# A change to a kernel

A Trainium2 kernel in Tile for eight cores. Each change is traced through the code before it is run; then its result is given, and at the end why.

## The inputs

From the reference program:

~~~python
kernel_name = 'mk_adj_resnorm_d2_adj_r2_fb0e44'
_drawn_inputs = setup_float32
def setup_float32(seed: int=0):
    np.random.seed(seed)
    _w = jnp.asarray
    def _rec_inputs():
        import jax
        import jax.numpy as jnp
        _gk = jax.random.key(0)
        x = -0.0002928 + 1 * jax.random.normal(jax.random.fold_in(_gk, 1), (32, 256, 256), jnp.float32)
        _w = (1.0 + jnp.arange(256, dtype=jnp.float32)) ** (-0.5)
        _w = _w / _w.mean()
        _pij = jnp.clip(0.015625 * _w[:, None] * _w[None, :], 0.0, 1.0)
        _a = jax.random.uniform(jax.random.fold_in(_gk, 2), (32, 256, 256)) < _pij
        _a = jnp.logical_or(_a, jnp.swapaxes(_a, -1, -2))
        _a = jnp.logical_or(_a, jnp.eye(256, dtype=bool))
        _af = _a.astype(jnp.float32)
        _af = _af * jax.random.uniform(jax.random.fold_in(_gk, 3), (32, 256, 256), jnp.float32, 0.05, 1)
        adj = _af
        return (x, adj)
    x, adj = _rec_inputs()
    def _L0_gnn_setup():
        import jax, jax.numpy as jnp
        import numpy as np
        B, N, DIN, DOUT, K = (4, 1024, 256, 256, 3)
        key = jax.random.key(0)
        ks = jax.random.split(key, 8)
        X = jax.random.normal(ks[0], (B, N, DIN), dtype=jnp.float32)
        A = jax.random.uniform(ks[1], (B, N, N), dtype=jnp.float32)
        Wv = jax.random.normal(ks[2], (DIN, DOUT), dtype=jnp.float32) * 0.02
        bv = jax.random.normal(ks[3], (DOUT,), dtype=jnp.float32) * 0.02
        aw = jax.random.normal(ks[4], (2 * DOUT, 1), dtype=jnp.float32) * 0.05
        ab = jax.random.normal(ks[5], (1,), dtype=jnp.float32) * 0.05
        Wk = jax.random.normal(ks[6], (K, DIN, DOUT), dtype=jnp.float32) * 0.02
        bk = jax.random.normal(ks[7], (K, DOUT), dtype=jnp.float32) * 0.02
        return {'X': X, 'A': A, 'Wv': Wv, 'bv': bv, 'aw': aw, 'ab': ab, 'Wk': Wk, 'bk': bk}
    _L0_gnn_all = _L0_gnn_setup()
    _L0_gnn_in = {k: v for k, v in _L0_gnn_all.items() if k in ('Wv', 'bv', 'aw', 'ab', 'Wk', 'bk')}
    del _L0_gnn_all
    def _L1_gnn_setup():
        import jax, jax.numpy as jnp
        import numpy as np
        EPS = 1e-06
        key = jax.random.key(0)
        k1, k2, k3 = jax.random.split(key, 3)
        B, N, F, O = (8, 2048, 256, 256)
        x = jax.random.normal(k1, (B, N, F), dtype=jnp.float32)
        adj = jax.random.uniform(k2, (B, N, N), dtype=jnp.float32)
        W = jax.random.normal(k3, (O, 2 * F), dtype=jnp.float32) * (1.0 / np.sqrt(2 * F))
        return {'x': x, 'adj': adj, 'W': W}
    _L1_gnn_all = _L1_gnn_setup()
    _L1_gnn_in = {k: v for k, v in _L1_gnn_all.items() if k in ('W',)}
    del _L1_gnn_all
    return {'x': x, 'adj': adj, 'L0_gnn_Wv': _L0_gnn_in['Wv'], 'L0_gnn_bv': _L0_gnn_in['bv'], 'L0_gnn_aw': _L0_gnn_in['aw'], 'L0_gnn_ab': _L0_gnn_in['ab'], 'L0_gnn_Wk': _L0_gnn_in['Wk'], 'L0_gnn_bk': _L0_gnn_in['bk'], 'L1_gnn_W': _L1_gnn_in['W']}
def setup_float32(seed=0):
    import zlib
    import numpy as np
    out = dict(_drawn_inputs(seed))
    spreads = {}
    factors = {'L0_gnn_Wv': 3.249, 'L0_gnn_bv': 8.0, 'L0_gnn_aw': 3.373}
    for name, (base, spread) in spreads.items():
        noise = np.random.default_rng([zlib.crc32(name.encode()), seed]).standard_normal(out[name].shape)
        drawn = base * np.exp(spread * noise) if base else spread * noise
        out[name] = jnp.asarray(drawn.astype(out[name].dtype))
    for name, factor in factors.items():
        out[name] = (out[name] * factor).astype(out[name].dtype)
    return out
def setup_inputs():
    return {k: jnp.asarray(v).astype(jnp.bfloat16) for k, v in setup_float32(0).items()}
~~~

## The kernel

This version passes the check below.

~~~python
from concourse import bass, mybir
from concourse.libnrt import PhysicalAddress, logical_to_physical_core_id
from concourse.replica_groups import get_dma_mask_from_physical
BF = mybir.dt.bfloat16
F32 = mybir.dt.float32
ACT = mybir.ActivationFunctionType
ALU = mybir.AluOpType
G = 4
N = 256
D = 256
def input_shard_spec():
    b = (("core_a", "core_b", "hbm"), None, None)
    return {"x": b, "adj": b}
def setup(nc, cp, wp, ps, ins, st):
    ident = cp.tile([128, 128], BF, name="ident")
    nc.gpsimd.memset(ident[:], 0.0)
    nc.gpsimd.affine_select(
        out=ident[:], in_=ident[:], compare_op=ALU.not_equal, fill=1.0, base=0,
        pattern=[[-1, 128]], channel_multiplier=1,
    )
    ones = cp.tile([128, 128], BF, name="ones")
    nc.vector.memset(ones[:], 1.0)
    mhalf = cp.tile([128, 2], F32, name="mhalf")
    nc.gpsimd.memset(mhalf[:], -0.5)
    wv = cp.tile([128, 2, 256], BF, name="wv")
    awb = cp.tile([128, 2, 256], BF, name="awb")
    bvb = cp.tile([128, 256], BF, name="bvb")
    abb = cp.tile([128, 1], BF, name="abb")
    wk = cp.tile([128, 3, 2, 256], BF, name="wk")
    bk = cp.tile([3, 256], BF, name="bk")
    w1 = cp.tile([128, 2, 512], BF, name="w1")
    nc.sync.dma_start(out=wv[:], in_=ins["L0_gnn_Wv"].rearrange("(k p) o -> p k o", p=128))
    aw = ins["L0_gnn_aw"].rearrange("(h o) one -> one h o", h=2)
    nc.gpsimd.dma_start(out=awb[:], in_=aw.broadcast_to([128, 2, 256]))
    nc.gpsimd.dma_start(out=bvb[:], in_=ins["L0_gnn_bv"].rearrange("(one o) -> one o", one=1).broadcast_to([128, 256]))
    nc.gpsimd.dma_start(out=abb[:], in_=ins["L0_gnn_ab"].rearrange("(one o) -> one o", one=1).broadcast_to([128, 1]))
    nc.scalar.dma_start(out=wk[:], in_=ins["L0_gnn_Wk"].rearrange("n (k p) o -> p n k o", p=128))
    nc.gpsimd.dma_start(out=bk[:], in_=ins["L0_gnn_bk"][:, :])
    nc.scalar.dma_start(out=w1[:], in_=ins["L1_gnn_W"].rearrange("(k p) f -> p k f", p=128))
    junk = cp.tile([128, 256], F32, name="junk")
    wa = cp.tile([128, 2, 2], F32, name="wa")
    for h in range(2):
        for k in range(2):
            nc.vector.tensor_tensor_reduce(
                out=junk[:], in0=wv[:, k, :], in1=awb[:, h, :], scale=1.0, scalar=0.0,
                op0=ALU.mult, op1=ALU.add, accum_out=wa[:, k, h:h + 1])
    wsj = cp.tile([128, 2, 1], BF, name="wsj")
    nc.vector.tensor_copy(out=wsj[:], in_=wa[:, :, 0:1])
    wsi = cp.tile([128, 2, 128], BF, name="wsi")
    for k in range(2):
        nc.vector.tensor_scalar(out=wsi[:, k, :], in0=ones[:], scalar1=wa[:, k, 1:2], scalar2=None, op0=ALU.mult)
    aws = cp.tile([128, 256], F32, name="aws")
    nc.vector.tensor_tensor(out=aws[:], in0=awb[:, 0, :], in1=awb[:, 1, :], op=ALU.add)
    c0 = cp.tile([128, 1], F32, name="c0")
    nc.vector.tensor_tensor_reduce(out=junk[:], in0=bvb[:], in1=aws[:], scale=1.0, scalar=0.0,
                                   op0=ALU.mult, op1=ALU.add, accum_out=c0[:])
    cc = cp.tile([128, 1], F32, name="cc")
    nc.vector.tensor_tensor(out=cc[:], in0=c0[:], in1=abb[:], op=ALU.add)
    wt = cp.tile([128, 2, 2, 256], BF, name="wt")
    for h in range(2):
        tp = ps.tile([128, 1024], BF, name="tp", tag="ps")
        for k in range(2):
            for o in range(2):
                nc.tensor.transpose(tp[:, k * 256 + o * 128:k * 256 + o * 128 + 128],
                                    w1[:, o, h * 256 + k * 128:h * 256 + k * 128 + 128], ident[:])
        nc.vector.tensor_copy(out=wt[:, h, :, :], in_=tp[:, 0:512].rearrange("p (k o) -> p k o", k=2))
    st.update(ident=ident, ones=ones, mhalf=mhalf, wk=wk, bk=bk, wt=wt, wsj=wsj, wsi=wsi, cc=cc)
def rstd(nc, wp, st, acc, eps, name):
    v = wp.tile([128, 2], F32, name=name + "v", tag=name + "v")
    if isinstance(eps, float):
        nc.gpsimd.tensor_scalar(out=v[:], in0=acc[:], scalar1=1.0 / D, scalar2=eps, op0=ALU.mult, op1=ALU.add)
    else:
        nc.vector.scalar_tensor_tensor(out=v[:], in0=acc[:], scalar=1.0 / D, in1=eps[:], op0=ALU.mult, op1=ALU.add)
    r = wp.tile([128, 2], F32, name=name, tag=name)
    nc.gpsimd.tensor_tensor(out=r[:], in0=v[:], in1=st["mhalf"][:], op=ALU.pow)
    return r
def graph(nc, wp, ps, st, x, a, out):
    ident, ones, wk, bk, wt = (st[k] for k in ("ident", "ones", "wk", "bk", "wt"))
    def T(shape, dt, name):
        return wp.tile(shape, dt, name=name, tag=name)
    def P(name, dt=F32):
        return ps.tile([128, 512 if dt == F32 else 1024], dt, name=name, tag="ps")
    mm = nc.tensor.matmul
    tp = P("tp", BF)
    for src, base in ((x, 0), (a, 512)):
        for k in range(2):
            for t in range(2):
                nc.tensor.transpose(tp[:, base + k * 256 + t * 128:base + k * 256 + t * 128 + 128],
                                    src[:, t, k * 128:k * 128 + 128], ident[:])
    xat = T([128, 2, 2, 256], BF, "xat")
    nc.vector.tensor_copy(out=xat[:], in_=tp[:].rearrange("p (m k o) -> p m k o", m=2, k=2))
    xt, at = xat[:, 0], xat[:, 1]
    pe = P("pe")
    for k in range(2):
        mm(pe[:, 0:256], lhsT=st["wsi"][:, k, :], rhs=xt[:, k, :], start=k == 0, stop=k == 1)
    for t in range(2):
        for k in range(2):
            mm(pe[:, 256 + t:257 + t], lhsT=xt[:, k, t * 128:t * 128 + 128], rhs=st["wsj"][:, k, :], start=k == 0, stop=k == 1)
    for t in range(2):
        for k in range(2):
            mm(pe[:, 258 + t:259 + t], lhsT=at[:, k, t * 128:t * 128 + 128], rhs=ones[:, 0:1], start=k == 0, stop=k == 1)
    sj = T([128, 2], F32, "sj")
    nc.vector.tensor_scalar(out=sj[:], in0=pe[:, 256:258], scalar1=st["cc"][:], scalar2=None, op0=ALU.add)
    dg = T([128, 2], F32, "dg")
    nc.vector.tensor_scalar(out=dg[:], in0=pe[:, 258:260], scalar1=1e-6, scalar2=None, op0=ALU.max)
    ed = T([128, 2], F32, "ed")
    nc.vector.scalar_tensor_tensor(out=ed[:], in0=dg[:], scalar=1e-5, in1=dg[:], op0=ALU.mult, op1=ALU.mult)
    s2 = T([128, 2], F32, "s2")
    nc.vector.tensor_scalar(out=s2[:], in0=sj[:], scalar1=0.2, scalar2=None, op0=ALU.mult)
    e1 = T([128, 2, 256], BF, "e1")
    e2 = T([128, 2, 256], BF, "e2")
    for t in range(2):
        nc.scalar.activation(out=e1[:, t, :], in_=pe[:, 0:256], func=ACT.Exp, bias=sj[:, t:t + 1], scale=1.0)
        nc.scalar.activation(out=e2[:, t, :], in_=pe[:, 0:256], func=ACT.Exp, bias=s2[:, t:t + 1], scale=0.2)
    ex = T([128, 2, 256], BF, "ex")
    nc.vector.tensor_tensor(out=ex[:], in0=e1[:], in1=e2[:], op=ALU.max)
    al = T([128, 2, 256], BF, "al")
    nc.vector.tensor_tensor(out=al[:], in0=ex[:], in1=at, op=ALU.mult)
    pr = P("pr")
    for t in range(2):
        for k in range(2):
            mm(pr[:, 256 + t:257 + t], lhsT=al[:, k, t * 128:t * 128 + 128], rhs=ones[:, 0:1], start=k == 0, stop=k == 1)
    sp = T([128, 2], F32, "sp")
    nc.vector.tensor_scalar(out=sp[:], in0=pr[:, 256:258], scalar1=1e-12, scalar2=None, op0=ALU.add)
    rs = T([128, 2], F32, "rs")
    nc.vector.reciprocal(out=rs[:], in_=sp[:])
    dr = T([128, 2, 128], BF, "dr")
    for t in range(2):
        nc.vector.tensor_scalar(out=dr[:, t, :], in0=ident[:], scalar1=rs[:, t:t + 1], scalar2=None, op0=ALU.mult)
    mm(pr[:, 0:256], lhsT=ones[:], rhs=dr[:].rearrange("p t i -> p (t i)"), start=True, stop=True)
    tt = T([128, 2, 256], BF, "tt")
    nc.vector.tensor_tensor(out=tt[:], in0=al[:], in1=pr[:, 0:256].rearrange("p (one i) -> p one i", one=1).broadcast_to([128, 2, 256]), op=ALU.mult)
    p1 = P("p1")
    for f in range(2):
        for k in range(2):
            mm(p1[:, f * 256:f * 256 + 256], lhsT=x[:, k, f * 128:f * 128 + 128], rhs=tt[:, k, :], start=k == 0, stop=k == 1)
    r1 = T([128, 2, 256], BF, "r1")
    nc.scalar.copy(out=r1[:], in_=p1[:].rearrange("p (f i) -> p f i", f=2))
    pu = P("pu")
    for t in range(2):
        for k in range(2):
            mm(pu[:, t * 256:t * 256 + 256], lhsT=xt[:, k, t * 128:t * 128 + 128], rhs=wk[:, 1, k, :], start=k == 0, stop=False)
        for k in range(2):
            mm(pu[:, t * 256:t * 256 + 256], lhsT=r1[:, k, t * 128:t * 128 + 128], rhs=wk[:, 2, k, :], start=False, stop=k == 1)
    u = T([128, 2, 256], BF, "u")
    nc.scalar.copy(out=u[:], in_=pu[:].rearrange("p (f i) -> p f i", f=2))
    ph = P("ph")
    for t in range(2):
        o = ph[:, t * 256:t * 256 + 256]
        for k in range(2):
            mm(o, lhsT=xt[:, k, t * 128:t * 128 + 128], rhs=wk[:, 0, k, :], start=k == 0, stop=False)
        mm(o, lhsT=ones[0:3, :], rhs=bk[:], start=False, stop=False)
        for k in range(2):
            mm(o, lhsT=tt[:, k, t * 128:t * 128 + 128], rhs=u[:, k, :], start=False, stop=k == 1)
    def norm_stats(p, res, name):
        z = T([128, 2, 256], BF, name + "z")
        sm = T([128, 2], F32, name + "s")
        for t in range(2):
            nc.vector.scalar_tensor_tensor(out=z[:, t, :], in0=p[:, t * 256:t * 256 + 256], scalar=0.0, in1=res[:, t, :],
                                           op0=ALU.max, op1=ALU.add, accum_out=sm[:, t:t + 1])
        nm = T([128, 2], F32, name + "m")
        nc.vector.tensor_scalar(out=nm[:], in0=sm[:], scalar1=-1.0 / D, scalar2=None, op0=ALU.mult)
        jk = T([128, 256], BF, name + "j")
        va = T([128, 2], F32, name + "q")
        for t in range(2):
            nc.scalar.activation(out=jk[:], in_=z[:, t, :], func=ACT.Square, bias=nm[:, t:t + 1], scale=1.0, accum_out=va[:, t:t + 1])
        return z, nm, va
    z, nm, va = norm_stats(ph, x, "a")
    rz = rstd(nc, wp, st, va, 1e-5, "rz")
    x1 = T([128, 2, 256], BF, "x1")
    xd = T([128, 2, 256], BF, "xd")
    rd = T([128, 2], F32, "rd")
    nc.vector.tensor_tensor(out=rd[:], in0=rz[:], in1=dg[:], op=ALU.mult)
    for t in range(2):
        nc.vector.tensor_scalar(out=xd[:, t, :], in0=z[:, t, :], scalar1=nm[:, t:t + 1], scalar2=rd[:, t:t + 1], op0=ALU.add, op1=ALU.mult)
        nc.vector.tensor_scalar(out=x1[:, t, :], in0=z[:, t, :], scalar1=nm[:, t:t + 1], scalar2=rz[:, t:t + 1], op0=ALU.add, op1=ALU.mult)
    pq = P("pq", BF)
    for k in range(2):
        for t in range(2):
            nc.tensor.transpose(pq[:, k * 256 + t * 128:k * 256 + t * 128 + 128], xd[:, t, k * 128:k * 128 + 128], ident[:])
    xdt = T([128, 2, 256], BF, "xdt")
    nc.scalar.copy(out=xdt[:], in_=pq[:, 0:512].rearrange("p (f i) -> p f i", f=2))
    p2 = P("p2")
    for f in range(2):
        for k in range(2):
            mm(p2[:, f * 256:f * 256 + 256], lhsT=x1[:, k, f * 128:f * 128 + 128], rhs=at[:, k, :], start=k == 0, stop=k == 1)
    ax = T([128, 2, 256], BF, "ax")
    nc.scalar.copy(out=ax[:], in_=p2[:].rearrange("p (f i) -> p f i", f=2))
    po = P("po")
    for t in range(2):
        o = po[:, t * 256:t * 256 + 256]
        for k in range(2):
            mm(o, lhsT=xdt[:, k, t * 128:t * 128 + 128], rhs=wt[:, 0, k, :], start=k == 0, stop=False)
        for k in range(2):
            mm(o, lhsT=ax[:, k, t * 128:t * 128 + 128], rhs=wt[:, 1, k, :], start=False, stop=k == 1)
    y, nm2, va2 = norm_stats(po, xd, "b")
    ry = rstd(nc, wp, st, va2, ed, "ry")
    for t in range(2):
        nc.vector.tensor_scalar(out=out[:, t, :], in0=y[:, t, :], scalar1=nm2[:, t:t + 1], scalar2=ry[:, t:t + 1], op0=ALU.add, op1=ALU.mult)
def kernel(tc, ins, outs):
    nc = tc.nc
    out = outs[0]
    with tc.sbuf_pool(name="const", bufs=1) as cp, tc.sbuf_pool(name="work", bufs=2) as wp, \
            tc.psum_pool(name="ps", bufs=8) as ps:
        xs, As = [], []
        for g in range(G):
            x = cp.tile([128, 2, 256], BF, name=f"x{g}")
            a = cp.tile([128, 2, 256], BF, name=f"a{g}")
            nc.sync.dma_start(out=x[:], in_=ins["x"][g].rearrange("(t p) d -> p t d", p=128))
            nc.sync.dma_start(out=a[:], in_=ins["adj"][g].rearrange("(t p) d -> p t d", p=128))
            xs.append(x)
            As.append(a)
        st = {}
        setup(nc, cp, wp, ps, ins, st)
        every = [cp.tile([128, 8, 2, 256], BF, name=f"ev{g}") for g in range(G)]
        with tc.collective(replica_groups=[list(range(8))], shared_outs=[e[:] for e in every], sems=G) as cc:
            for g in range(G):
                graph(nc, wp, ps, st, xs[g], As[g], every[g][:, 0])
                gather(tc, cc, cc.sems[g], every[g], out.rearrange("(r g) (t p) d -> g p r t d", r=8, p=128)[g])
def route(arm):
    node = arm.node_id_4
    first = arm.logical - arm.logical % 8
    phys = [logical_to_physical_core_id(first + r, node) for r in range(8)]
    masks = [get_dma_mask_from_physical(p, phys[0]) for p in phys]
    return arm.logical % 8, PhysicalAddress.from_phys(phys[0], node), masks
def gather(tc, cc, sem, every, out):
    nc = tc.nc
    for arm in tc.SwitchCoreId([mybir.EngineType.Pool, mybir.EngineType.SP], n=128):
        me, pa, masks = route(arm)
        if me == 0:
            cc.wait_entry_barrier(synchronizes=[every[:, 1]])
            cc.wait_inc(sem, sum(m.bit_count() for m in masks[1:]), acquire=[every[:]])
            for t in range(2):
                nc.sync.dma_start(out=out[:, :, t, :], in_=every[:, :, t, :])
        else:
            cc.remote_dma(every[:, me], every[:, 0], remote_sem=sem, pid=pa.pnc, routing_id=pa.rid, dma_engine_mask=masks[me])
~~~

## The check

Each version is built for the chip and then run in the instruction-level simulator with its race detector on. The run must end, and the outputs must be finite and agree with the reference within bounds. A version can fail by a data race, a semaphore race, a deadlock, NaN or inf, wrong values, a read of memory that it has not written, or a refusal by the build. The simulator fills memory that was never written with NaN and refuses most reads of bytes that still belong to an earlier tile. Tile gives a tile its slot at its first write; tiles of one tag take their slots in the order in which the code first writes them, while other ready work may be reordered; a deadlock over slots is found when the kernel is built.

## Change 1, to the kernel above

~~~diff
--- before.py
+++ after.py
@@ -5,230 +5,377 @@
 F32 = mybir.dt.float32
 ACT = mybir.ActivationFunctionType
 ALU = mybir.AluOpType
+ENG = mybir.EngineType
 G = 4
 N = 256
 D = 256
+HOP = 130
+STAGGER = 2500
 def input_shard_spec():
     b = (("core_a", "core_b", "hbm"), None, None)
     return {"x": b, "adj": b}
-def setup(nc, cp, wp, ps, ins, st):
-    ident = cp.tile([128, 128], BF, name="ident")
+class Plan:
+    def __init__(self):
+        self.ops = []
+        self.writer, self.readers, self.avail = {}, {}, {}
+    def add(self, g, eng, dur, fn, reads=(), writes=()):
+        i = len(self.ops)
+        deps, t0 = set(), 0
+        for r in reads:
+            if r in self.writer:
+                deps.add(self.writer[r])
+            t0 = max(t0, self.avail.get(r, 0))
+        for w in writes:
+            deps.update(self.readers.get(w, ()))
+            if w in self.writer:
+                deps.add(self.writer[w])
+        for r in reads:
+            self.readers.setdefault(r, []).append(i)
+        for w in writes:
+            self.writer[w] = i
+            self.readers[w] = []
+        deps.discard(i)
+        self.ops.append((g, eng, dur, fn, sorted(deps), t0))
+    def run(self):
+        ops = self.ops
+        n = len(ops)
+        tail = [0] * n
+        succ = [[] for _ in range(n)]
+        for i, o in enumerate(ops):
+            for d in o[4]:
+                succ[d].append(i)
+        for i in reversed(range(n)):
+            o = ops[i]
+            tail[i] = o[2] + max([tail[s] + (HOP if ops[s][1] != o[1] else 0) for s in succ[i]], default=0)
+        left = [len(o[4]) for o in ops]
+        ready = [o[5] for o in ops]
+        free = {}
+        cand = [i for i in range(n) if not left[i]]
+        done = 0
+        while cand:
+            best = None
+            for i in cand:
+                g, eng = ops[i][0], ops[i][1]
+                s = max(free.get(eng, 0), ready[i])
+                key = (s, -(tail[i] - g * STAGGER))
+                if best is None or key < best[0]:
+                    best = (key, i)
+            i = best[1]
+            cand.remove(i)
+            g, eng, dur, fn, _, _ = ops[i]
+            s = best[0][0]
+            free[eng] = s + dur
+            fn()
+            for j in succ[i]:
+                ready[j] = max(ready[j], s + dur + (HOP if ops[j][1] != eng else 0))
+                left[j] -= 1
+                if not left[j]:
+                    cand.append(j)
+            done = max(done, s + dur)
+        return done
+def kernel_ops(nc, plan, cp, ps, st, xs, As, outs):
+    add = plan.add
+    P_, A_, V_, L_ = "pe", "act", "dve", "pool"
+    mm = nc.tensor.matmul
+    ident, ones, mhalf, wk, bkp, wt, wsj, wsi, cc = (
+        st[k] for k in ("ident", "ones", "mhalf", "wk", "bkp", "wt", "wsj", "wsi", "cc"))
+    wv, awb, bvb, abb, w1 = (st[k] for k in ("wv", "awb", "bvb", "abb", "w1"))
+    def MM(n):
+        return int(n * 0.5)
+    junk = cp.tile([128, 256], F32, name="junk")
+    wa = cp.tile([128, 2, 2], F32, name="wa")
+    for h in (1, 0):
+        for k in range(2):
+            add(-2, V_, 335, lambda h=h, k=k: nc.vector.tensor_tensor_reduce(
+                out=junk[:], in0=wv[:, k, :], in1=awb[:, h, :], scale=1.0, scalar=0.0,
+                op0=ALU.mult, op1=ALU.add, accum_out=wa[:, k, h:h + 1]), ["wv", "awb"], [f"wa{h}{k}"])
+    for k in range(2):
+        add(-2, V_, 160, lambda k=k: nc.vector.tensor_scalar(
+            out=wsi[:, k, :], in0=ones[:], scalar1=wa[:, k, 1:2], scalar2=None, op0=ALU.mult),
+            [f"wa1{k}", "ones"], [f"wsi{k}"])
+    add(-2, V_, 75, lambda: nc.vector.tensor_copy(out=wsj[:], in_=wa[:, :, 0:1]), ["wa00", "wa01"], ["wsj"])
+    aws = cp.tile([128, 256], F32, name="aws")
+    c0 = cp.tile([128, 1], F32, name="c0")
+    add(-2, L_, 550, lambda: nc.gpsimd.tensor_tensor(out=aws[:], in0=awb[:, 0, :], in1=awb[:, 1, :], op=ALU.add), ["awb"], ["aws"])
+    add(-2, V_, 335, lambda: nc.vector.tensor_tensor_reduce(
+        out=junk[:], in0=bvb[:], in1=aws[:], scale=1.0, scalar=0.0,
+        op0=ALU.mult, op1=ALU.add, accum_out=c0[:]), ["bvb", "aws"], ["c0"])
+    add(-2, V_, 75, lambda: nc.vector.tensor_tensor(out=cc[:], in0=c0[:], in1=abb[:], op=ALU.add), ["c0", "abb"], ["cc"])
+    slot = [0] * G
+    def bank(g, dt=F32):
+        s = slot[g] % 2
+        slot[g] += 1
+        return ps.tile([128, 512 if dt == F32 else 1024], dt, name=f"b{g}{s}", tag=f"b{g}{s}"), f"b{g}{s}"
+    def weights_t(g):
+        for h in range(2):
+            box = {}
+            s = slot[g] % 2
+            slot[g] += 1
+            key = f"b{g}{s}"
+            def tr(h=h, s=s, box=box):
+                box["t"] = ps.tile([128, 1024], BF, name=f"b{g}{s}", tag=f"b{g}{s}")
+                for k in range(2):
+                    for o in range(2):
+                        nc.tensor.transpose(box["t"][:, k * 256 + o * 128:k * 256 + o * 128 + 128],
+                                            w1[:, o, h * 256 + k * 128:h * 256 + k * 128 + 128], ident[:])
+            add(g, P_, MM(512), tr, ["w1", "ident"], [key])
+            add(g, V_, 331, lambda h=h, box=box: nc.vector.tensor_copy(
+                out=wt[:, h, :, :], in_=box["t"][:, 0:512].rearrange("p (k o) -> p k o", k=2)), [key], [f"wt{h}"])
+    def graph(g, x, a, out):
+        nx, na = f"x{g}", f"a{g}"
+        def T(shape, dt, name):
+            return cp.tile(shape, dt, name=f"{name}_{g}")
+        def K(s):
+            return f"{s}_{g}"
+        def alloc(dt=F32):
+            s = slot[g] % 2
+            slot[g] += 1
+            box = []
+            def get():
+                if not box:
+                    box.append(ps.tile([128, 512 if dt == F32 else 1024], dt, name=f"b{g}{s}", tag=f"b{g}{s}"))
+                return box[0]
+            return get, f"b{g}{s}"
+        tp, ktp = alloc(BF)
+        def transp(src, base):
+            for k in range(2):
+                for t in range(2):
+                    nc.tensor.transpose(tp()[:, base + k * 256 + t * 128:base + k * 256 + t * 128 + 128],
+                                        src[:, t, k * 128:k * 128 + 128], ident[:])
+        add(g, P_, MM(512), lambda: transp(x, 0), [nx, "ident"], [ktp])
+        add(g, P_, MM(512), lambda: transp(a, 512), [na, "ident"], [ktp])
+        xat = T([128, 2, 2, 256], BF, "xat")
+        add(g, V_, 598, lambda: nc.vector.tensor_copy(out=xat[:], in_=tp()[:].rearrange("p (m k o) -> p m k o", m=2, k=2)),
+            [ktp], [K("xat")])
+        xt, at = xat[:, 0], xat[:, 1]
+        pe, kpe = alloc()
+        def fpe():
+            for k in range(2):
+                mm(pe()[:, 0:256], lhsT=wsi[:, k, :], rhs=xt[:, k, :], start=k == 0, stop=k == 1)
+            for t in range(2):
+                for k in range(2):
+                    mm(pe()[:, 256 + t:257 + t], lhsT=xt[:, k, t * 128:t * 128 + 128], rhs=wsj[:, k, :], start=k == 0, stop=k == 1)
+            for t in range(2):
+                for k in range(2):
+                    mm(pe()[:, 258 + t:259 + t], lhsT=at[:, k, t * 128:t * 128 + 128], rhs=ones[:, 0:1], start=k == 0, stop=k == 1)
+        add(g, P_, MM(512) + 216, fpe, [K("xat"), "wsi0", "wsi1", "wsj", "ones"], [kpe])
+        sj = T([128, 2], F32, "sj")
+        dg = T([128, 2], F32, "dg")
+        ed = T([128, 2], F32, "ed")
+        s2 = T([128, 2], F32, "s2")
+        add(g, V_, 75, lambda: nc.vector.tensor_scalar(out=sj[:], in0=pe()[:, 256:258], scalar1=cc[:], scalar2=None, op0=ALU.add),
+            [kpe, "cc"], [K("sj")])
+        add(g, V_, 75, lambda: nc.vector.tensor_scalar(out=s2[:], in0=sj[:], scalar1=0.2, scalar2=None, op0=ALU.mult),
+            [K("sj")], [K("s2")])
+        add(g, V_, 75, lambda: nc.vector.tensor_scalar(out=dg[:], in0=pe()[:, 258:260], scalar1=1e-6, scalar2=None, op0=ALU.max),
+            [kpe], [K("dg")])
+        add(g, V_, 75, lambda: nc.vector.scalar_tensor_tensor(out=ed[:], in0=dg[:], scalar=1e-5, in1=dg[:], op0=ALU.mult, op1=ALU.mult),
+            [K("dg")], [K("ed")])
+        e1 = T([128, 2, 256], BF, "e1")
+        e2 = T([128, 2, 256], BF, "e2")
+        for t in range(2):
+            add(g, A_, 358, lambda t=t: nc.scalar.activation(out=e1[:, t, :], in_=pe()[:, 0:256], func=ACT.Exp, bias=sj[:, t:t + 1], scale=1.0),
+                [kpe, K("sj")], [K(f"e1{t}")])
+            add(g, A_, 358, lambda t=t: nc.scalar.activation(out=e2[:, t, :], in_=pe()[:, 0:256], func=ACT.Exp, bias=s2[:, t:t + 1], scale=0.2),
+                [kpe, K("s2")], [K(f"e2{t}")])
+        ex = T([128, 2, 256], BF, "ex")
+        add(g, V_, 335, lambda: nc.vector.tensor_tensor(out=ex[:], in0=e1[:], in1=e2[:], op=ALU.max),
+            [K("e10"), K("e11"), K("e20"), K("e21")], [K("ex")])
+        al = T([128, 2, 256], BF, "al")
+        add(g, V_, 335, lambda: nc.vector.tensor_tensor(out=al[:], in0=ex[:], in1=at, op=ALU.mult), [K("ex"), K("xat")], [K("al")])
+        pr, kpr = alloc()
+        def fs():
+            for t in range(2):
+                for k in range(2):
+                    mm(pr()[:, 256 + t:257 + t], lhsT=al[:, k, t * 128:t * 128 + 128], rhs=ones[:, 0:1], start=k == 0, stop=k == 1)
+        add(g, P_, 108, fs, [K("al"), "ones"], [kpr])
+        sp = T([128, 2], F32, "sp")
+        rs = T([128, 2], F32, "rs")
+        dr = T([128, 2, 128], BF, "dr")
+        add(g, V_, 75, lambda: nc.vector.tensor_scalar(out=sp[:], in0=pr()[:, 256:258], scalar1=1e-12, scalar2=None, op0=ALU.add),
+            [kpr], [K("sp")])
+        add(g, V_, 85, lambda: nc.vector.reciprocal(out=rs[:], in_=sp[:]), [K("sp")], [K("rs")])
+        for t in range(2):
+            add(g, V_, 160, lambda t=t: nc.vector.tensor_scalar(out=dr[:, t, :], in0=ident[:], scalar1=rs[:, t:t + 1], scalar2=None, op0=ALU.mult),
+                [K("rs"), "ident"], [K(f"dr{t}")])
+        add(g, P_, MM(256), lambda: mm(pr()[:, 0:256], lhsT=ones[:], rhs=dr[:].rearrange("p t i -> p (t i)"), start=True, stop=True),
+            [K("dr0"), K("dr1")], [kpr])
+        tt = T([128, 2, 256], BF, "tt")
+        add(g, V_, 602, lambda: nc.vector.tensor_tensor(
+            out=tt[:], in0=al[:], in1=pr()[:, 0:256].rearrange("p (one i) -> p one i", one=1).broadcast_to([128, 2, 256]), op=ALU.mult),
+            [kpr, K("al")], [K("tt")])
+        p1, kp1 = alloc()
+        def fp1(f):
+            for k in range(2):
+                mm(p1()[:, f * 256:f * 256 + 256], lhsT=x[:, k, f * 128:f * 128 + 128], rhs=tt[:, k, :], start=k == 0, stop=k == 1)
+        for f in range(2):
+            add(g, P_, MM(512), lambda f=f: fp1(f), [K("tt"), nx], [kp1])
+        r1 = T([128, 2, 256], BF, "r1")
+        add(g, A_, 478, lambda: nc.scalar.copy(out=r1[:], in_=p1()[:].rearrange("p (f i) -> p f i", f=2)), [kp1], [K("r1")])
+        pu, kpu = alloc()
+        def proj(p, lhs, w, t, start, stop):
+            for k in range(2):
+                mm(p()[:, t * 256:t * 256 + 256], lhsT=lhs[:, k, t * 128:t * 128 + 128], rhs=w[:, k, :],
+                   start=start and k == 0, stop=stop and k == 1)
+        def fpu(t):
+            proj(pu, xt, wk[:, 1], t, True, False)
+            proj(pu, r1, wk[:, 2], t, False, True)
+        for t in range(2):
+            add(g, P_, MM(1024), lambda t=t: fpu(t), [K("xat"), K("r1"), "wk1", "wk2"], [kpu])
+        u = T([128, 2, 256], BF, "u")
+        add(g, A_, 478, lambda: nc.scalar.copy(out=u[:], in_=pu()[:].rearrange("p (f i) -> p f i", f=2)), [kpu], [K("u")])
+        ph, kph = alloc()
+        def fph(t):
+            o = ph()[:, t * 256:t * 256 + 256]
+            proj(ph, xt, wk[:, 0], t, True, False)
+            mm(o, lhsT=ones[:], rhs=bkp[:], start=False, stop=False)
+            proj(ph, tt, u, t, False, True)
+        for t in range(2):
+            add(g, P_, MM(1280), lambda t=t: fph(t), [K("xat"), K("tt"), K("u"), "wk0", "bkp"], [kph])
+        def norm_stats(p, kp, res, kres, c):
+            z = T([128, 2, 256], BF, c + "z")
+            sm = T([128, 2], F32, c + "s")
+            nm = T([128, 2], F32, c + "m")
+            jk = T([128, 2, 256], BF, c + "j")
+            va = T([128, 2], F32, c + "q")
+            for t in range(2):
+                add(g, V_, 335, lambda t=t: nc.vector.scalar_tensor_tensor(
+                    out=z[:, t, :], in0=p()[:, t * 256:t * 256 + 256], scalar=0.0, in1=res[:, t, :],
+                    op0=ALU.max, op1=ALU.add, accum_out=sm[:, t:t + 1]), [kp] + kres, [K(c + f"z{t}")])
+            add(g, V_, 75, lambda: nc.vector.tensor_scalar(out=nm[:], in0=sm[:], scalar1=-1.0 / D, scalar2=None, op0=ALU.mult),
+                [K(c + "z0"), K(c + "z1")], [K(c + "nm")])
+            for t in range(2):
+                add(g, A_, 492, lambda t=t: nc.scalar.activation(
+                    out=jk[:, t, :], in_=z[:, t, :], func=ACT.Square, bias=nm[:, t:t + 1], scale=1.0, accum_out=va[:, t:t + 1]),
+                    [K(c + f"z{t}"), K(c + "nm")], [K(c + f"va{t}")])
+            return z, nm, va
+        def rstd(va, c, eps):
+            v = T([128, 2], F32, c + "v")
+            r = T([128, 2], F32, c + "r")
+            kva = [K(c + "va0"), K(c + "va1")]
+            if isinstance(eps, float):
+                add(g, V_, 75, lambda: nc.vector.tensor_scalar(out=v[:], in0=va[:], scalar1=1.0 / D, scalar2=eps, op0=ALU.mult, op1=ALU.add),
+                    kva, [K(c + "v")])
+            else:
+                add(g, V_, 75, lambda: nc.vector.scalar_tensor_tensor(out=v[:], in0=va[:], scalar=1.0 / D, in1=eps[:], op0=ALU.mult, op1=ALU.add),
+                    kva + [K("ed")], [K(c + "v")])
+            add(g, L_, 664, lambda: nc.gpsimd.tensor_tensor(out=r[:], in0=v[:], in1=mhalf[:], op=ALU.pow), [K(c + "v"), "mhalf"], [K(c + "r")])
+            return r
+        z, nm, va = norm_stats(ph, kph, x, [nx], "a")
+        rz = rstd(va, "a", 1e-5)
+        x1 = T([128, 2, 256], BF, "x1")
+        xd = T([128, 2, 256], BF, "xd")
+        for t in range(2):
+            add(g, V_, 256, lambda t=t: nc.vector.tensor_scalar(out=x1[:, t, :], in0=z[:, t, :], scalar1=nm[:, t:t + 1], scalar2=rz[:, t:t + 1], op0=ALU.add, op1=ALU.mult),
+                [K(f"az{t}"), K("ar"), K("anm")], [K(f"x1{t}")])
+        rd = T([128, 2], F32, "rd")
+        add(g, V_, 75, lambda: nc.vector.tensor_tensor(out=rd[:], in0=rz[:], in1=dg[:], op=ALU.mult), [K("ar"), K("dg")], [K("rd")])
+        for t in range(2):
+            add(g, L_, 455, lambda t=t: nc.gpsimd.tensor_scalar(out=xd[:, t, :], in0=z[:, t, :], scalar1=nm[:, t:t + 1], scalar2=rd[:, t:t + 1], op0=ALU.add, op1=ALU.mult),
+                [K(f"az{t}"), K("rd"), K("anm")], [K(f"xd{t}")])
+        p2, kp2 = alloc()
+        pq, kpq = alloc(BF)
+        def fp2(f):
+            for k in range(2):
+                mm(p2()[:, f * 256:f * 256 + 256], lhsT=x1[:, k, f * 128:f * 128 + 128], rhs=at[:, k, :], start=k == 0, stop=k == 1)
+        for f in range(2):
+            add(g, P_, MM(512), lambda f=f: fp2(f), [K("x10"), K("x11"), K("xat")], [kp2])
+        ax = T([128, 2, 256], BF, "ax")
+        add(g, A_, 478, lambda: nc.scalar.copy(out=ax[:], in_=p2()[:].rearrange("p (f i) -> p f i", f=2)), [kp2], [K("ax")])
+        def fpq(t):
+            for k in range(2):
+                nc.tensor.transpose(pq()[:, k * 256 + t * 128:k * 256 + t * 128 + 128], xd[:, t, k * 128:k * 128 + 128], ident[:])
+        for t in range(2):
+            add(g, P_, MM(256), lambda t=t: fpq(t), [K(f"xd{t}"), "ident"], [kpq])
+        xdt = T([128, 2, 256], BF, "xdt")
+        add(g, A_, 478, lambda: nc.scalar.copy(out=xdt[:], in_=pq()[:, 0:512].rearrange("p (f i) -> p f i", f=2)), [kpq], [K("xdt")])
+        po, kpo = alloc()
+        def fpo(t):
+            proj(po, ax, wt[:, 1], t, True, False)
+            proj(po, xdt, wt[:, 0], t, False, True)
+        for t in range(2):
+            add(g, P_, MM(1024), lambda t=t: fpo(t), [K("xdt"), K("ax"), "wt0", "wt1"], [kpo])
+        y, nm2, va2 = norm_stats(po, kpo, xd, [K("xd0"), K("xd1")], "b")
+        ry = rstd(va2, "b", ed)
+        for t in range(2):
+            add(g, V_, 256, lambda t=t: nc.vector.tensor_scalar(out=out[:, t, :], in0=y[:, t, :], scalar1=nm2[:, t:t + 1], scalar2=ry[:, t:t + 1], op0=ALU.add, op1=ALU.mult),
+                [K(f"bz{t}"), K("br"), K("bnm")], [K(f"o{t}")])
+    for g in range(G):
+        if g == G - 1:
+            weights_t(g)
+        graph(g, xs[g], As[g], outs[g])
+def kernel(tc, ins, outs):
+    nc = tc.nc
+    out = outs[0].rearrange("(r g) (t p) d -> g p r t d", r=8, p=128)
+    with tc.sbuf_pool(name="const", bufs=1) as cp, tc.psum_pool(name="ps", bufs=1) as ps:
+        every = [cp.tile([128, 8, 2, 256], BF, name=f"ev{g}") for g in range(G)]
+        xs = [cp.tile([128, 2, 256], BF, name=f"x{g}") for g in range(G)]
+        As = [cp.tile([128, 2, 256], BF, name=f"a{g}") for g in range(G)]
+        st = {k: cp.tile(s, d, name=k) for k, s, d in (
+            ("ident", [128, 128], BF), ("ones", [128, 128], BF), ("mhalf", [128, 2], F32),
+            ("wv", [128, 2, 256], BF), ("awb", [128, 2, 256], BF), ("bvb", [128, 256], BF), ("abb", [128, 1], BF),
+            ("wk", [128, 3, 2, 256], BF), ("bkp", [128, 256], BF), ("w1", [128, 2, 512], BF),
+            ("wt", [128, 2, 2, 256], BF), ("wsj", [128, 2, 1], BF), ("wsi", [128, 2, 128], BF), ("cc", [128, 1], F32))}
+        engs = {ENG.PE, ENG.Activation, ENG.DVE, ENG.Pool, ENG.SP}
+        with tc.collective(replica_groups=[list(range(8))], shared_outs=[e[:] for e in every], sems=G) as cc, \
+                tc.manual_schedule(engines=engs):
+            plan = Plan()
+            load(nc, plan, ins, st, xs, As)
+            kernel_ops(nc, plan, cp, ps, st, xs, As, [e[:, 0] for e in every])
+            for g in range(G):
+                plan.add(g, "pool", 1000, lambda g=g: gather(tc, cc, cc.sems[g], every[g], out[g], g == 0), [f"o0_{g}", f"o1_{g}"], [])
+            print("plan", plan.run())
+def load(nc, plan, ins, st, xs, As):
+    nc.vector.memset(st["ones"][:], 1.0)
+    nc.vector.memset(st["bkp"][:], 0.0)
+    ident = st["ident"]
     nc.gpsimd.memset(ident[:], 0.0)
     nc.gpsimd.affine_select(
         out=ident[:], in_=ident[:], compare_op=ALU.not_equal, fill=1.0, base=0,
         pattern=[[-1, 128]], channel_multiplier=1,
     )
-    ones = cp.tile([128, 128], BF, name="ones")
-    nc.vector.memset(ones[:], 1.0)
-    mhalf = cp.tile([128, 2], F32, name="mhalf")
-    nc.gpsimd.memset(mhalf[:], -0.5)
-    wv = cp.tile([128, 2, 256], BF, name="wv")
-    awb = cp.tile([128, 2, 256], BF, name="awb")
-    bvb = cp.tile([128, 256], BF, name="bvb")
-    abb = cp.tile([128, 1], BF, name="abb")
-    wk = cp.tile([128, 3, 2, 256], BF, name="wk")
-    bk = cp.tile([3, 256], BF, name="bk")
-    w1 = cp.tile([128, 2, 512], BF, name="w1")
-    nc.sync.dma_start(out=wv[:], in_=ins["L0_gnn_Wv"].rearrange("(k p) o -> p k o", p=128))
+    nc.gpsimd.memset(st["mhalf"][:], -0.5)
+    t = [2300]
+    def dma(eng, names, out, in_):
+        eng.dma_start(out=out, in_=in_)
+        for n in names:
+            plan.avail[n] = t[0]
+        t[0] += 380
+    def row(ap):
+        return ap.rearrange("(one o) -> one o", one=1)
+    def rows(ap):
+        return ap.rearrange("(t p) d -> p t d", p=128)
+    def xa(g):
+        dma(nc.sync, [f"x{g}"], xs[g][:], rows(ins["x"][g]))
+        dma(nc.sync, [f"a{g}"], As[g][:], rows(ins["adj"][g]))
     aw = ins["L0_gnn_aw"].rearrange("(h o) one -> one h o", h=2)
-    nc.gpsimd.dma_start(out=awb[:], in_=aw.broadcast_to([128, 2, 256]))
-    nc.gpsimd.dma_start(out=bvb[:], in_=ins["L0_gnn_bv"].rearrange("(one o) -> one o", one=1).broadcast_to([128, 256]))
-    nc.gpsimd.dma_start(out=abb[:], in_=ins["L0_gnn_ab"].rearrange("(one o) -> one o", one=1).broadcast_to([128, 1]))
-    nc.scalar.dma_start(out=wk[:], in_=ins["L0_gnn_Wk"].rearrange("n (k p) o -> p n k o", p=128))
-    nc.gpsimd.dma_start(out=bk[:], in_=ins["L0_gnn_bk"][:, :])
-    nc.scalar.dma_start(out=w1[:], in_=ins["L1_gnn_W"].rearrange("(k p) f -> p k f", p=128))
-    junk = cp.tile([128, 256], F32, name="junk")
-    wa = cp.tile([128, 2, 2], F32, name="wa")
-    for h in range(2):
-        for k in range(2):
-            nc.vector.tensor_tensor_reduce(
-                out=junk[:], in0=wv[:, k, :], in1=awb[:, h, :], scale=1.0, scalar=0.0,
-                op0=ALU.mult, op1=ALU.add, accum_out=wa[:, k, h:h + 1])
-    wsj = cp.tile([128, 2, 1], BF, name="wsj")
-    nc.vector.tensor_copy(out=wsj[:], in_=wa[:, :, 0:1])
-    wsi = cp.tile([128, 2, 128], BF, name="wsi")
-    for k in range(2):
-        nc.vector.tensor_scalar(out=wsi[:, k, :], in0=ones[:], scalar1=wa[:, k, 1:2], scalar2=None, op0=ALU.mult)
-    aws = cp.tile([128, 256], F32, name="aws")
-    nc.vector.tensor_tensor(out=aws[:], in0=awb[:, 0, :], in1=awb[:, 1, :], op=ALU.add)
-    c0 = cp.tile([128, 1], F32, name="c0")
-    nc.vector.tensor_tensor_reduce(out=junk[:], in0=bvb[:], in1=aws[:], scale=1.0, scalar=0.0,
-                                   op0=ALU.mult, op1=ALU.add, accum_out=c0[:])
-    cc = cp.tile([128, 1], F32, name="cc")
-    nc.vector.tensor_tensor(out=cc[:], in0=c0[:], in1=abb[:], op=ALU.add)
-    wt = cp.tile([128, 2, 2, 256], BF, name="wt")
-    for h in range(2):
-        tp = ps.tile([128, 1024], BF, name="tp", tag="ps")
-        for k in range(2):
-            for o in range(2):
-                nc.tensor.transpose(tp[:, k * 256 + o * 128:k * 256 + o * 128 + 128],
-                                    w1[:, o, h * 256 + k * 128:h * 256 + k * 128 + 128], ident[:])
-        nc.vector.tensor_copy(out=wt[:, h, :, :], in_=tp[:, 0:512].rearrange("p (k o) -> p k o", k=2))
-    st.update(ident=ident, ones=ones, mhalf=mhalf, wk=wk, bk=bk, wt=wt, wsj=wsj, wsi=wsi, cc=cc)
-def rstd(nc, wp, st, acc, eps, name):
-    v = wp.tile([128, 2], F32, name=name + "v", tag=name + "v")
-    if isinstance(eps, float):
-        nc.gpsimd.tensor_scalar(out=v[:], in0=acc[:], scalar1=1.0 / D, scalar2=eps, op0=ALU.mult, op1=ALU.add)
-    else:
-        nc.vector.scalar_tensor_tensor(out=v[:], in0=acc[:], scalar=1.0 / D, in1=eps[:], op0=ALU.mult, op1=ALU.add)
-    r = wp.tile([128, 2], F32, name=name, tag=name)
-    nc.gpsimd.tensor_tensor(out=r[:], in0=v[:], in1=st["mhalf"][:], op=ALU.pow)
-    return r
-def graph(nc, wp, ps, st, x, a, out):
-    ident, ones, wk, bk, wt = (st[k] for k in ("ident", "ones", "wk", "bk", "wt"))
-    def T(shape, dt, name):
-        return wp.tile(shape, dt, name=name, tag=name)
-    def P(name, dt=F32):
-        return ps.tile([128, 512 if dt == F32 else 1024], dt, name=name, tag="ps")
-    mm = nc.tensor.matmul
-    tp = P("tp", BF)
-    for src, base in ((x, 0), (a, 512)):
-        for k in range(2):
-            for t in range(2):
-                nc.tensor.transpose(tp[:, base + k * 256 + t * 128:base + k * 256 + t * 128 + 128],
-                                    src[:, t, k * 128:k * 128 + 128], ident[:])
-    xat = T([128, 2, 2, 256], BF, "xat")
-    nc.vector.tensor_copy(out=xat[:], in_=tp[:].rearrange("p (m k o) -> p m k o", m=2, k=2))
-    xt, at = xat[:, 0], xat[:, 1]
-    pe = P("pe")
-    for k in range(2):
-        mm(pe[:, 0:256], lhsT=st["wsi"][:, k, :], rhs=xt[:, k, :], start=k == 0, stop=k == 1)
-    for t in range(2):
-        for k in range(2):
-            mm(pe[:, 256 + t:257 + t], lhsT=xt[:, k, t * 128:t * 128 + 128], rhs=st["wsj"][:, k, :], start=k == 0, stop=k == 1)
-    for t in range(2):
-        for k in range(2):
-            mm(pe[:, 258 + t:259 + t], lhsT=at[:, k, t * 128:t * 128 + 128], rhs=ones[:, 0:1], start=k == 0, stop=k == 1)
-    sj = T([128, 2], F32, "sj")
-    nc.vector.tensor_scalar(out=sj[:], in0=pe[:, 256:258], scalar1=st["cc"][:], scalar2=None, op0=ALU.add)
-    dg = T([128, 2], F32, "dg")
-    nc.vector.tensor_scalar(out=dg[:], in0=pe[:, 258:260], scalar1=1e-6, scalar2=None, op0=ALU.max)
-    ed = T([128, 2], F32, "ed")
-    nc.vector.scalar_tensor_tensor(out=ed[:], in0=dg[:], scalar=1e-5, in1=dg[:], op0=ALU.mult, op1=ALU.mult)
-    s2 = T([128, 2], F32, "s2")
-    nc.vector.tensor_scalar(out=s2[:], in0=sj[:], scalar1=0.2, scalar2=None, op0=ALU.mult)
-    e1 = T([128, 2, 256], BF, "e1")
-    e2 = T([128, 2, 256], BF, "e2")
-    for t in range(2):
-        nc.scalar.activation(out=e1[:, t, :], in_=pe[:, 0:256], func=ACT.Exp, bias=sj[:, t:t + 1], scale=1.0)
-        nc.scalar.activation(out=e2[:, t, :], in_=pe[:, 0:256], func=ACT.Exp, bias=s2[:, t:t + 1], scale=0.2)
-    ex = T([128, 2, 256], BF, "ex")
-    nc.vector.tensor_tensor(out=ex[:], in0=e1[:], in1=e2[:], op=ALU.max)
-    al = T([128, 2, 256], BF, "al")
-    nc.vector.tensor_tensor(out=al[:], in0=ex[:], in1=at, op=ALU.mult)
-    pr = P("pr")
-    for t in range(2):
-        for k in range(2):
-            mm(pr[:, 256 + t:257 + t], lhsT=al[:, k, t * 128:t * 128 + 128], rhs=ones[:, 0:1], start=k == 0, stop=k == 1)
-    sp = T([128, 2], F32, "sp")
-    nc.vector.tensor_scalar(out=sp[:], in0=pr[:, 256:258], scalar1=1e-12, scalar2=None, op0=ALU.add)
-    rs = T([128, 2], F32, "rs")
-    nc.vector.reciprocal(out=rs[:], in_=sp[:])
-    dr = T([128, 2, 128], BF, "dr")
-    for t in range(2):
-        nc.vector.tensor_scalar(out=dr[:, t, :], in0=ident[:], scalar1=rs[:, t:t + 1], scalar2=None, op0=ALU.mult)
-    mm(pr[:, 0:256], lhsT=ones[:], rhs=dr[:].rearrange("p t i -> p (t i)"), start=True, stop=True)
-    tt = T([128, 2, 256], BF, "tt")
-    nc.vector.tensor_tensor(out=tt[:], in0=al[:], in1=pr[:, 0:256].rearrange("p (one i) -> p one i", one=1).broadcast_to([128, 2, 256]), op=ALU.mult)
-    p1 = P("p1")
-    for f in range(2):
-        for k in range(2):
-            mm(p1[:, f * 256:f * 256 + 256], lhsT=x[:, k, f * 128:f * 128 + 128], rhs=tt[:, k, :], start=k == 0, stop=k == 1)
-    r1 = T([128, 2, 256], BF, "r1")
-    nc.scalar.copy(out=r1[:], in_=p1[:].rearrange("p (f i) -> p f i", f=2))
-    pu = P("pu")
-    for t in range(2):
-        for k in range(2):
-            mm(pu[:, t * 256:t * 256 + 256], lhsT=xt[:, k, t * 128:t * 128 + 128], rhs=wk[:, 1, k, :], start=k == 0, stop=False)
-        for k in range(2):
-            mm(pu[:, t * 256:t * 256 + 256], lhsT=r1[:, k, t * 128:t * 128 + 128], rhs=wk[:, 2, k, :], start=False, stop=k == 1)
-    u = T([128, 2, 256], BF, "u")
-    nc.scalar.copy(out=u[:], in_=pu[:].rearrange("p (f i) -> p f i", f=2))
-    ph = P("ph")
-    for t in range(2):
-        o = ph[:, t * 256:t * 256 + 256]
-        for k in range(2):
-            mm(o, lhsT=xt[:, k, t * 128:t * 128 + 128], rhs=wk[:, 0, k, :], start=k == 0, stop=False)
-        mm(o, lhsT=ones[0:3, :], rhs=bk[:], start=False, stop=False)
-        for k in range(2):
-            mm(o, lhsT=tt[:, k, t * 128:t * 128 + 128], rhs=u[:, k, :], start=False, stop=k == 1)
-    def norm_stats(p, res, name):
-        z = T([128, 2, 256], BF, name + "z")
-        sm = T([128, 2], F32, name + "s")
-        for t in range(2):
-            nc.vector.scalar_tensor_tensor(out=z[:, t, :], in0=p[:, t * 256:t * 256 + 256], scalar=0.0, in1=res[:, t, :],
-                                           op0=ALU.max, op1=ALU.add, accum_out=sm[:, t:t + 1])
-        nm = T([128, 2], F32, name + "m")
-        nc.vector.tensor_scalar(out=nm[:], in0=sm[:], scalar1=-1.0 / D, scalar2=None, op0=ALU.mult)
-        jk = T([128, 256], BF, name + "j")
-        va = T([128, 2], F32, name + "q")
-        for t in range(2):
-            nc.scalar.activation(out=jk[:], in_=z[:, t, :], func=ACT.Square, bias=nm[:, t:t + 1], scale=1.0, accum_out=va[:, t:t + 1])
-        return z, nm, va
-    z, nm, va = norm_stats(ph, x, "a")
-    rz = rstd(nc, wp, st, va, 1e-5, "rz")
-    x1 = T([128, 2, 256], BF, "x1")
-    xd = T([128, 2, 256], BF, "xd")
-    rd = T([128, 2], F32, "rd")
-    nc.vector.tensor_tensor(out=rd[:], in0=rz[:], in1=dg[:], op=ALU.mult)
-    for t in range(2):
-        nc.vector.tensor_scalar(out=xd[:, t, :], in0=z[:, t, :], scalar1=nm[:, t:t + 1], scalar2=rd[:, t:t + 1], op0=ALU.add, op1=ALU.mult)
-        nc.vector.tensor_scalar(out=x1[:, t, :], in0=z[:, t, :], scalar1=nm[:, t:t + 1], scalar2=rz[:, t:t + 1], op0=ALU.add, op1=ALU.mult)
-    pq = P("pq", BF)
-    for k in range(2):
-        for t in range(2):
-            nc.tensor.transpose(pq[:, k * 256 + t * 128:k * 256 + t * 128 + 128], xd[:, t, k * 128:k * 128 + 128], ident[:])
-    xdt = T([128, 2, 256], BF, "xdt")
-    nc.scalar.copy(out=xdt[:], in_=pq[:, 0:512].rearrange("p (f i) -> p f i", f=2))
-    p2 = P("p2")
-    for f in range(2):
-        for k in range(2):
-            mm(p2[:, f * 256:f * 256 + 256], lhsT=x1[:, k, f * 128:f * 128 + 128], rhs=at[:, k, :], start=k == 0, stop=k == 1)
-    ax = T([128, 2, 256], BF, "ax")
-    nc.scalar.copy(out=ax[:], in_=p2[:].rearrange("p (f i) -> p f i", f=2))
-    po = P("po")
-    for t in range(2):
-        o = po[:, t * 256:t * 256 + 256]
-        for k in range(2):
-            mm(o, lhsT=xdt[:, k, t * 128:t * 128 + 128], rhs=wt[:, 0, k, :], start=k == 0, stop=False)
-        for k in range(2):
-            mm(o, lhsT=ax[:, k, t * 128:t * 128 + 128], rhs=wt[:, 1, k, :], start=False, stop=k == 1)
-    y, nm2, va2 = norm_stats(po, xd, "b")
-    ry = rstd(nc, wp, st, va2, ed, "ry")
-    for t in range(2):
-        nc.vector.tensor_scalar(out=out[:, t, :], in0=y[:, t, :], scalar1=nm2[:, t:t + 1], scalar2=ry[:, t:t + 1], op0=ALU.add, op1=ALU.mult)
-def kernel(tc, ins, outs):
-    nc = tc.nc
-    out = outs[0]
-    with tc.sbuf_pool(name="const", bufs=1) as cp, tc.sbuf_pool(name="work", bufs=2) as wp, \
-            tc.psum_pool(name="ps", bufs=8) as ps:
-        xs, As = [], []
-        for g in range(G):
-            x = cp.tile([128, 2, 256], BF, name=f"x{g}")
-            a = cp.tile([128, 2, 256], BF, name=f"a{g}")
-            nc.sync.dma_start(out=x[:], in_=ins["x"][g].rearrange("(t p) d -> p t d", p=128))
-            nc.sync.dma_start(out=a[:], in_=ins["adj"][g].rearrange("(t p) d -> p t d", p=128))
-            xs.append(x)
-            As.append(a)
-        st = {}
-        setup(nc, cp, wp, ps, ins, st)
-        every = [cp.tile([128, 8, 2, 256], BF, name=f"ev{g}") for g in range(G)]
-        with tc.collective(replica_groups=[list(range(8))], shared_outs=[e[:] for e in every], sems=G) as cc:
-            for g in range(G):
-                graph(nc, wp, ps, st, xs[g], As[g], every[g][:, 0])
-                gather(tc, cc, cc.sems[g], every[g], out.rearrange("(r g) (t p) d -> g p r t d", r=8, p=128)[g])
+    wk = ins["L0_gnn_Wk"]
+    dma(nc.sync, ["wv"], st["wv"][:], rows(ins["L0_gnn_Wv"]))
+    dma(nc.scalar, ["awb"], st["awb"][:], aw.broadcast_to([128, 2, 256]))
+    xa(0)
+    dma(nc.scalar, ["bvb"], st["bvb"][:], row(ins["L0_gnn_bv"]).broadcast_to([128, 256]))
+    dma(nc.scalar, ["abb"], st["abb"][:], row(ins["L0_gnn_ab"]).broadcast_to([128, 1]))
+    xa(1)
+    for k in (1, 2):
+        dma(nc.sync, [f"wk{k}"], st["wk"][:, k], rows(wk[k]))
+    xa(2)
+    dma(nc.gpsimd, ["bkp"], st["bkp"][0:3, :], ins["L0_gnn_bk"][:, :])
+    dma(nc.sync, ["wk0"], st["wk"][:, 0], rows(wk[0]))
+    xa(3)
+    dma(nc.sync, ["w1"], st["w1"][:], rows(ins["L1_gnn_W"]))
 def route(arm):
     node = arm.node_id_4
     first = arm.logical - arm.logical % 8
     phys = [logical_to_physical_core_id(first + r, node) for r in range(8)]
     masks = [get_dma_mask_from_physical(p, phys[0]) for p in phys]
     return arm.logical % 8, PhysicalAddress.from_phys(phys[0], node), masks
-def gather(tc, cc, sem, every, out):
+def gather(tc, cc, sem, every, out, first):
     nc = tc.nc
-    for arm in tc.SwitchCoreId([mybir.EngineType.Pool, mybir.EngineType.SP], n=128):
+    for arm in tc.SwitchCoreId([ENG.Pool, ENG.SP], n=128):
         me, pa, masks = route(arm)
         if me == 0:
-            cc.wait_entry_barrier(synchronizes=[every[:, 1]])
+            if first:
+                cc.wait_entry_barrier(synchronizes=[every[:, 1]])
             cc.wait_inc(sem, sum(m.bit_count() for m in masks[1:]), acquire=[every[:]])
             for t in range(2):
                 nc.sync.dma_start(out=out[:, :, t, :], in_=every[:, :, t, :])
~~~

### Trace

1. The diff, in order.
 - New constants `ENG`, `HOP`, `STAGGER`.
 - `Plan`: a list scheduler with string keys. `add` derives dependencies and `run` calls the closures in a chosen order.
 - `kernel_ops` replaces `setup`, `rstd` and `graph`. Work tiles become one per graph, PSUM tags become `b{g}{s}`, some work moves to Pool, and the weight transposes move to `weights_t`.
 - `kernel`: tiles made up front, `tc.manual_schedule` on five engines, gathers added to the plan.
 - `load`: all input DMAs, plus a zero-padded `bkp` of 128 rows.
 - `gather`: the entry barrier only where `first`.

2. How `Plan.add` orders things. For each read, `if r in self.writer: deps.add(self.writer[r])`; for each write, `deps.update(self.readers.get(w, ()))` plus the previous writer. A read therefore depends only on a writer added earlier in program text. A writer added later depends on all readers already recorded. `run` issues an op only when `left` is 0, so an op comes after all those its edges name in the issue order, which `manual_schedule` then takes as the order on each listed engine.

3. PSUM tags. Each graph has slots 0 and 1, so there are 8 tags with `bufs=1`, each one 2 KiB bank (512 fp32 or 1024 bf16): 8 banks of 8. For g = 0 the slots are tp 0, pe 1, pr 0, p1 1, pu 0, ph 1, p2 0, pq 1, po 0. Could p1 open `b01` while the exponentials still read pe? They list `kpe`, so they are in `readers["b01"]`, and p1's first op takes them as dependencies. The box is filled inside the closure, at the first write. For po on `b00`, the reader `ax` of p2 precedes it. This closes.

4. Accumulation groups. In `fpe` the columns 0:256, 256, 257, 258 and 259 are each opened and closed in turn, and `fph(t)` closes before the next t by the writer-to-writer edge. The Trainium skill's page on PSUM says `first_mm` clears the bits, not the data, over the bank, so closed sums survive. In pr, the later matmul with `start=True` covers 0:256 after `sp`, which is in the readers of `kpr`, has read 256:258. No group is open across another's start.

5. Closures. Loop variables are bound by `t=t`, `k=k`, `h=h`, `g=g`, and `box=box` in `weights_t`. Inside `graph`, `z, nm, va` and `y, nm2, va2` are distinct names, and `rstd` has its own `v` and `r`. Does any lambda see a rebound name? None found.

6. Keys made without the plan. "ones", "ident" and "mhalf" have no plan writer, but `load` emits their memsets before `plan.run()`. The DMA names "wv", "awb", "x0" and so on are likewise emitted in `load`, before any op. `bkp` is zeroed on all 128 partitions and rows 0:3 are then loaded, so `lhsT=ones[:]` adds just the three bias rows. Those bytes are written in time.

7. Keys made inside the plan, for the setup values: `wa{h}{k}`, `wsi0`, `wsi1`, `wsj`, `aws`, `c0` and `cc` are all added before the loop `for g in range(G)`, so the reads in `graph(0)` find their writers.

8. That leaves "wt0" and "wt1". The only writer of `wt` is in `weights_t`: `add(g, V_, 331, ... out=wt[:, h, :, :] ..., [key], [f"wt{h}"])`. It is called from `if g == G - 1: weights_t(g)`, thus at g = 3 only, with G = 4. The reader is `fpo`, with reads `[K("xdt"), K("ax"), "wt0", "wt1"]`. Does the read in graph 0 get an edge from the writer?
 - Trip g = 0: `graph(0)` adds two `fpo` ops. "wt0" is not in `self.writer`, so no dependency arises; "wt0" is not in `avail` either. `readers["wt0"]` gains two entries.
 - Trips g = 1 and 2: the same, making six readers recorded for each of "wt0" and "wt1".
 - Trip g = 3: `weights_t(3)` adds the copy with `writes = ["wt0"]`. `deps.update(self.readers.get("wt0"))` makes the copy depend on all six `fpo` ops of graphs 0 to 2, and h = 1 does the same for "wt1". After that `graph(3)` reads with the proper edge.

9. Can another rule in `run` put the copy first? The copy's `left` counts those six `fpo` ops, which must each have been issued. The small priority terms (`tail`, `STAGGER`) only choose among ready candidates. The first `fpo(0)` of graph 0 is thus issued with `proj(po, ax, wt[:, 1], ...)` while no instruction has written `wt`. No DMA or memset in `load` touches `st["wt"]`; a search of `load` finds ones, bkp, ident, mhalf, wv, awb, x, a, bvb, abb, wk, w1. The tile is made by `cp.tile`, which by itself writes nothing, and a tile has its slot only at its first write.

10. Does the plan itself deadlock through this reversed edge? Graphs 0 to 2 need nothing of graph 3, and the transposes of `weights_t` need only `w1` and `ident`. The copies come after the six readers, and graph 3 comes after the copies. The graph of edges is acyclic and runs to the end, so the order printed is a real program with reads before the write. Tile's tracked dependencies cannot help: the copy follows the reads in program order, so it is treated as write-after-read.

11. Remaining places, briefly. Pool operands (`aws`, `xd`, the power) are all in SBUF, which the Trainium skill's GPSIMD page permits, as PSUM is what that engine cannot touch. The DMAs moved to `nc.scalar` keep bf16 on both sides, so there is no cast. The gathers read `o0_g` and `o1_g`, keys added by the last loop of each graph. `first` leaves the barrier to graph 0's gather only; how remote sends for other graphs stand to it is left open. SBUF: each graph's work tiles come to about 19 KiB, so four come to some 76 KiB, plus 32 KiB of `every` and about 25 KiB of inputs and weights, well under the usable size.

12. Weighing. The read of `wt` by graph 0's `fpo` before any write is certain on every schedule, because the dependency is inverted by the order of `add` calls. It outranks the open question of the barrier, which is at most possible. The forecast is a read of memory never written, met when the builder or simulator reaches the first `proj(po, ...)`; should that be let through, NaN would follow in graphs 0 to 2.

Verdict before the run: it reads memory that it has not written, or goes out of bounds (chance of passing: 3 in 100).

### Result

The version read memory that it had not written, or went out of bounds.

~~~text
concourse.bass_interp.WorkerFailure: Worker process crashed during simulation: 1 (exit code 1), 2 (exit code 1), 3 (exit code 1), 4 (exit code 1), 5 (exit code 1), 6 (exit code 1), 7 (exit code 1), 8 (exit code 1)
Worker 1 raised RuntimeError: Attempt to read data for sbuf tensor wt_122 (id: 28) accessed memory that's uninitialized
(The other workers' errors are in this exception's `raised`, and on stderr.)
~~~

## Trying a fix

Steps 8 and 9 found this fault: the message's `wt_122` is the tile `wt`, read uninitialised by worker 1, and all eight workers crashed. The writer must be added before any `fpo`; calling `weights_t(G - 1)` ahead of the loop keeps graph 3's banks for it.

~~~diff
--- before.py
+++ after.py
@@ -301,7 +301,6 @@
             add(g, V_, 256, lambda t=t: nc.vector.tensor_scalar(out=out[:, t, :], in0=y[:, t, :], scalar1=nm2[:, t:t + 1], scalar2=ry[:, t:t + 1], op0=ALU.add, op1=ALU.mult),
                 [K(f"bz{t}"), K("br"), K("bnm")], [K(f"o{t}")])
+    weights_t(G - 1)
     for g in range(G):
-        if g == G - 1:
-            weights_t(g)
         graph(g, xs[g], As[g], outs[g])
 def kernel(tc, ins, outs):
~~~

Both copies now enter `writer` before the four graphs are added, so every `fpo` takes edges from them. Slot 3 still advances by two, its first tile waits for the `b30` copy, and the tags stay at eight banks. No cycle arises, since the copies need only `w1` and `ident`. The main risk left is the entry barrier confined to `first`, which the earlier crash could have hidden; every other plan key read has its writer or its load first. Chance of passing: 74 in 100.

The patched version passed the check.

The run confirms that, with both `wt` copies added before any graph, no uninitialised read remains and the check passes; the patched version was not run on a chip. The patch cures the fault and keeps graph 3's two banks for the weight transposes. It gives up no part of the change. The barrier confined to `first` also passed, in the simulator only.

## Why change 1 failed

In `Plan.add` a read gets an edge only `if r in self.writer` already holds, so a writer added later is ordered after the reads already recorded instead of before them. The rule comes from the code. The passing kernel was protected because it ran `setup`, with its `wt` copies, before any `graph` call. On a chip the matmuls of three graphs would use stale SBUF bytes as weights, by the code's own order (not run).

The trace in hindsight. The forecast before the first run was right. Step 8 decided it, with step 9 showing that `run` cannot reorder past the inverted edge. Step 3 is right in its list of slots for g = 0; graphs 1 and 2 follow the same list, and `weights_t` takes two slots, so g = 3 keeps the same parity. Step 7 is sound. Step 11 left the barrier doubt open; the patched version keeps that `first` code, and its pass settles it for the simulator only. Step 11's SBUF estimates run high: by the printed shapes a graph's work tiles come to about 18 KiB per partition, four graphs' to about 71 KiB, and the inputs, weights and setup tiles to about 21 KiB; its conclusion that they fit stands.

To carry over. When a hand-written planner derives dependencies from the order of `add` calls, check for every key written inside the plan that the write whose value a read needs is added before that read, since a writer added later is silently ordered after it. A later write that only reuses the place belongs after the reads.
